# A change to a kernel

A Trainium2 kernel in raw Bass. Each change is traced through the code before it is run; then its result is given, and at the end why.

## The inputs

The reference program's inputs, by name, type and shape:

~~~text
L0_attn_hidden_states: float32 [4, 512, 512]
L0_attn_q_weight: float32 [512, 512]
L0_attn_q_scale: float32 [512]
L0_attn_k_weight: float32 [128, 512]
L0_attn_k_scale: float32 [128]
L0_attn_v_weight: float32 [128, 512]
L0_attn_v_scale: float32 [128]
L0_attn_o_weight: float32 [512, 512]
L0_attn_o_scale: float32 [512]
L0_ffn_w1: float32 [1792, 512]
L0_ffn_mean_w1: float32 [1792, 512]
L0_ffn_w2: float32 [512, 1792]
L0_ffn_mean_w2: float32 [512, 1792]
L0_ffn_w3: float32 [1792, 512]
L0_ffn_mean_w3: float32 [1792, 512]
~~~

## The kernel

This version passes the check below. Parts that the changes do not touch are left out, as marked.

~~~python
import numpy as np
import concourse.bass as bass
from concourse import mybir
from contextlib import ExitStack
FP32 = mybir.dt.float32
FP32R = mybir.dt.float32r
BF16 = mybir.dt.bfloat16
I32 = mybir.dt.int32
ALU = mybir.AluOpType
ACT = mybir.ActivationFunctionType
AX = mybir.AxisListType
P = 128
BATCH, SEQ, HID = 4, 512, 512
HEADS, KV_HEADS = 32, 8
HEAD_DIM = HID // HEADS
REP = HEADS // KV_HEADS
GROUPS = BATCH * KV_HEADS
INTER = 1792
KT = HID // P
TT = SEQ // P
NT = BATCH * TT
IT = INTER // P
QT, KTILE, VTILE, OT = 0, 4, 5, 6
WTILES = 10
# ... lines 25 to 27 left out
GUARD = 1e6
# ... lines 29 to 31 left out
def positive(eng, sem, value):
    if not isinstance(value, int) or value > 0:
        eng.wait_ge(sem, value)
def settle(eng):
    eng.nop(nofuse=True)
class Chain:
    def __init__(self, eng, sem):
        self.eng, self.sem, self.base, self.k, self.saved = eng, sem, 0, 0, 0
    def link(self, ins):
        ins.then_inc(self.sem, 1)
        self.k += 1
        self.eng.wait_ge(self.sem, self.base + self.k)
    def enter(self, i, per):
        self.saved, self.per = self.base + self.k, per
        self.base, self.k = self.saved + i * per, 0
    def leave(self, times):
        assert self.k == self.per, (self.k, self.per)
        self.base, self.k = self.saved + times * self.per, 0
def decoder_layer(nc, x, q_w, q_s, k_w, k_s, v_w, v_s, o_w, o_s, w1, m1, w2, m2, w3, m3, out):
    ctx = ExitStack()
    def sem(name):
        return ctx.enter_context(nc.semaphore(name))
    def sems(name, n):
        return [sem(f"{name}{i}") for i in range(n)]
    def region(scope):
        return lambda name, shape, dt=FP32: scope.enter_context(nc.sbuf_tensor(name, shape, dt))
    q_dram = nc.dram_tensor("q_parts", [GROUPS, 2, HEAD_DIM, REP, SEQ], FP32, kind="Internal").ap()
    k_dram = nc.dram_tensor("k_stack", [GROUPS, 4 * HEAD_DIM, SEQ], FP32, kind="Internal").ap()
    fac_dram = nc.dram_tensor("factors", [2, WTILES, P], FP32, kind="Internal").ap()
    att_dram = nc.dram_tensor("attended", [GROUPS // 4, TT, P, 4 * 64], FP32, kind="Internal").ap()
    x1_dram = nc.dram_tensor("residual", [NT, P, HID], FP32, kind="Internal").ap()
    keep = region(ctx)
    ident = keep("ident", [P, P])
# ... lines 65 to 79 stand in the diff
        scl = sb("scl", [P, WTILES])
        wstat = sb("wstat", [P, 6, WTILES])
        stats = sb("stats", [P, NT, 6])
# ... lines 83 to 89 stand in the diff
        q_hi = sb("q_hi", [P, 5, SEQ], FP32R)
# ... lines 91 to 98 stand in the diff
        k_slot = [sb(f"k_slot{s}", [STACK, SEQ], FP32R) for s in range(4)]
        v_slot = [sb(f"v_slot{s}", [P, TT, 32]) for s in range(2)]
        probs = [sb(f"probs{s}", [P, REP, SEQ]) for s in range(2)]
        nmx = [sb(f"nmx{s}", [P, REP * TT]) for s in range(2)]
        shift = [sb(f"shift{s}", [REP * TT, 2, P], FP32R) for s in range(2)]
# ... lines 104 to 129 stand in the diff
        mn = [sb(f"mn{p}", [P, 3, HID]) for p in range(2)]
        sg = [sb(f"sg{p}", [P, 3, HID]) for p in range(2)]
        dsum = sb("dsum", [P, 3, IT])
        dtot = sb("dtot", [P, 3])
# ... lines 134 to 149 stand in the diff
    w_in = sems("w_in", 3)
    scl_in = sem("scl_in")
# ... lines 152 to 157 left out
    fac_in = sem("fac_in")
# ... lines 159 to 161 left out
    xn_ok = sems("xn_ok", 2)
    xT_ok = sems("xT_ok", 2)
    xh_ok = sems("xh_ok", 2)
    xl_ok = sems("xl_ok", 2)
# ... lines 166 to 169 left out
    ql_ok = sem("ql_ok")
    part_out = sems("part_out", 5)
# ... lines 172 to 179 stand in the diff
    vs_ok = sem("vs_ok")
    s_mm = sem("s_mm")
# ... lines 182 to 185 left out
    shift_in = sems("shift_in", 4)
# ... lines 187 to 190 left out
    uT_ok = sem("uT_ok")
    rec_ok = sem("rec_ok")
# ... lines 193 to 198 stand in the diff
    o_mm = sem("o_mm")
# ... lines 200 to 236 stand in the diff
    @block.sync
    def _(sp):
        for b in range(BATCH):
            sp.dma_start(x_sb[:, b * TT:(b + 1) * TT, :],
                         x[b].rearrange("(t p) c -> p t c", p=P)).then_inc(x_in[b], 16)
        sp.wait_ge(wstat_ok, 3)
# ... lines 243 to 251 stand in the diff
                for m in range(5):
                    for part, (src, ready) in enumerate(((q_hi, qh_ok), (q_lo, ql_ok))):
                        sp.wait_ge(ready, 5 * b + m + 1)
                        if m < 4:
                            for half_tile in range(2):
                                g = 8 * b + 2 * m + half_tile
                                dst = q_dram[bass.ds(g, 1), part].rearrange("o d j t -> (o j) d t")
                                rows = src[64 * half_tile:64 * half_tile + 64, m, :].bitcast(FP32)
                                sp.dma_start(dst, rows).then_inc(part_out[m], 16)
                        else:
                            for copy in range(2):
                                r = (2 * part + copy) * HEAD_DIM
                                dst = k_dram[bass.ds(8 * b, 8), r:r + HEAD_DIM, :]
                                sp.dma_start(dst, src[:, m, :].bitcast(FP32)).then_inc(part_out[m], 16)
        for m in range(5):
            sp.wait_ge(part_out[m], BATCH * 64)
        sp.wait_ge(v_ok, BATCH)
        sp.wait_ge(slot_init, 14)
        def load_group(g, s):
# ... lines 271 to 274 left out
            sp.dma_start(k_slot[s][0:SHIFT_ROW].bitcast(FP32),
                         k_dram[bass.ds(g, 1)].rearrange("o r t -> (o r) t")).then_inc(slot_in[s], 16)
        def load_shift(g, s):
            for part, ready in enumerate((sh_hi, sh_lo)):
                sp.wait_ge(ready, g + 1)
                sp.dma_start(q_slot[s][SHIFT_ROW + part:SHIFT_ROW + part + 1].bitcast(FP32).rearrange("o j (t c) -> o (j t) c", c=P),
                             shift[s % 2][:, part, :].bitcast(FP32)).then_inc(shift_in[s], 16)
        def store_att(i, s):
            sp.wait_ge(att_ok, 4 * i + s + 1)
# ... lines 284 to 288 left out
        def sp_steps(i, first=False, last=False):
            for s in range(4):
                g = 4 * i + s
                if not (last and s > 0):
                    positive(sp, t_mm, 16 * g)
# ... lines 294 to 296 left out
                if not (first and s == 0):
                    store_att(*((i, s - 1) if s else (i - 1, 3)))
        sp_steps(0, first=True)
        with sp.Fori(1, GROUPS // 4 - 1) as i:
            sp_steps(i)
        sp_steps(GROUPS // 4 - 1, last=True)
# ... lines 303 to 317 stand in the diff
                    e = 2 * i + p
                    sp.wait_ge(tile_done[p], 3 * (lap * (IT // 2) + i))
                    for k, (w, m) in enumerate(((w1, m1), (w3, m3))):
                        sp.dma_start(wn[p][:, k, :], w[bass.ds(e * P, P), :]).then_inc(wn_in[p], 16)
                        sp.dma_start(mn[p][:, k, :], m[bass.ds(e * P, P), :]).then_inc(wn_in[p], 16)
                    for w, dst in ((w2, wn), (m2, mn)):
# ... lines 324 to 338 stand in the diff
        pool.wait_ge(const_ok, 1)
        nc.gpsimd.affine_select(out=ident[:], in_=ident[:], compare_op=ALU.not_equal, fill=1.0, base=0,
                                pattern=[[-1, P]], channel_multiplier=1).then_inc(const_ok, 1)
        pool.wait_ge(const_ok, 2)
        nc.gpsimd.tensor_copy(ident16[:], ident[:]).then_inc(const_ok, 1)
# ... lines 344 to 346 left out
        pool.wait_ge(stat_ch, 2 * NT + 1)
# ... lines 348 to 356 left out
        pool.wait_ge(v_ok, BATCH)
        for m in range(5):
            pool.wait_ge(part_out[m], BATCH * 64)
# ... lines 360 to 364 left out
        def fill_values(g, s):
            settle(pool)
            nc.gpsimd.tensor_copy(v_slot[s][:, :, 0:HEAD_DIM],
                                  v_sb[:, bass.ds(g, 1), :, :].rearrange("p o t d -> p (o t) d")).then_inc(vs_ok, 1)
# ... lines 369 to 371 left out
        def pool_steps(base, first=False, last=False):
# ... lines 373 to 383 left out
                        fill_values(g + 1, (s + 1) % 2)
        pool_steps(0, first=True)
# ... lines 386 to 412 stand in the diff
        for src, t0, tiles in ((q_s, QT, 4), (k_s, KTILE, 1), (v_s, VTILE, 1), (o_s, OT, 4)):
            act.dma_start(scl[:, t0:t0 + tiles], src.rearrange("(t p) -> p t", p=P),
                          allow_slow_non_contiguous=True).then_inc(scl_in, 16)
        act.wait_ge(wstat_ok, 1)
        for m in range(WTILES):
# ... lines 418 to 420 left out
        with act.Fori(0, 2) as i:
            for p in range(2):
                b = 2 * i + p
                for kt in range(KT):
# ... lines 425 to 427 left out
                    nc.scalar.activation(xh[p][:, kt, :], BANK[kt], ACT.Copy).then_inc(xh_ok[p], 1)
# ... lines 429 to 436 left out
        act.wait_ge(v_ok, BATCH)
        def act_steps(base, first=False, last=False):
# ... lines 439 to 449 left out
        def copy_u(g):
            act.wait_ge(pv_mm, 4 * g + 4)
            positive(act, uT_ok, g)
            nc.scalar.activation(u_sb[:], BANK[6], ACT.Copy).then_inc(u_ok, 1)
        act_steps(0, first=True)
        with act.Fori(1, GROUPS // 4 - 1) as i:
            act_steps(4 * i)
        act_steps(GROUPS - 4, last=True)
# ... lines 458 to 472 stand in the diff
                act.wait_ge(wT_mm[p], 3 * i)
                nc.scalar.activation(sg[p][:], wn[p][:], ACT.Sign).then_inc(sg_ok[p], 1)
            for p in range(2):
                for k, dst in enumerate((w1T, w3T, w2T)):
# ... lines 477 to 502 stand in the diff
            dve.wait_ge(w_in[n], (16, 32, 16)[n])
            chain.link(v.tensor_reduce(wstat[:, 0, t0:t0 + tiles], w_nat[:, t0:t0 + tiles, :], AX.X, ALU.add,
                                       apply_absolute_value=True))
        chain.link(v.tensor_scalar(wstat[:, 1, :], wstat[:, 0, :], 1.0 / HID, 1e-8, ALU.mult, ALU.max))
        v.reciprocal(wstat[:, 2, :], wstat[:, 1, :]).then_inc(wstat_ok, 1)
        dve.wait_ge(scl_in, 64)
        chain.link(v.tensor_tensor(wstat[:, 5, :], wstat[:, 1, :], scl[:], ALU.mult))
        v.tensor_scalar(wstat[:, 3, :], wstat[:, 5, :], -FLT_MAX, FLT_MAX, ALU.max, ALU.min).then_inc(wstat_ok, 1)
        chain.link(v.tensor_scalar(wstat[:, 0, :], wstat[:, 5, :], 0.0, 0.0, ALU.mult, ALU.is_equal))
        v.tensor_scalar(wstat[:, 4, :], wstat[:, 0, :], -1.0, 1.0, ALU.mult, ALU.add).then_inc(wstat_ok, 1)
        for t in range(NT):
            dve.wait_ge(x_in[t // TT], 16)
            v.bn_stats(stats[:, t, :], x_sb[:, t, :]).then_inc(stat_ch, 1)
        for t in range(NT):
            dve.wait_ge(stat_ch, NT)
            v.bn_aggr(mv[:, t, :], stats[:, t, :]).then_inc(stat_ch, 1)
        dve.wait_ge(stat_ch, 2 * NT)
        v.tensor_scalar(ve[:], mv[:, :, 1], EPS, None, ALU.add).then_inc(stat_ch, 1)
        for m in range(WTILES):
            dve.wait_ge(sgnT_ok, m + 1)
            dst = signs[:, :, m * P:(m + 1) * P] if m < OT else signs_o[:, :, (m - OT) * P:(m - OT + 1) * P]
# ... lines 524 to 530 stand in the diff
                dve.wait_ge(xT_ok[p], 4 * i)
                v.tensor_scalar(xn[p][:, t, :], x_sb[:, bass.ds(tile, 1), :].rearrange("p o c -> p (o c)"),
# ... lines 533 to 539 stand in the diff
                for kt in range(KT):
                    dve.wait_ge(xh_ok[p], 4 * i + kt + 1)
                    v.tensor_tensor(xl[p][:, kt, :], BANK[kt], xh[p][:, kt, :].bitcast(FP32),
                                    ALU.subtract).then_inc(xl_ok[p], 1)
            for p in range(2):
                b = 2 * i + p
                for m in range(5):
# ... lines 547 to 551 left out
                    v.tensor_scalar(g_alt[:], y, GUARD, -GUARD, ALU.min, ALU.max)
                    chain.link(v.tensor_scalar(g_mask[:], y, wstat[:, 4, m:m + 1], 0.0, ALU.mult, ALU.is_equal))
                    settle(dve)
# ... lines 555 to 572 stand in the diff
                last.then_inc(v_ok, 1)
            chain.leave(2)
        for m in range(5):
            dve.wait_ge(part_out[m], BATCH * 64)
# ... lines 577 to 589 left out
        def split_shift(g, s, reused):
# ... lines 591 to 593 left out
            src = BANK[7][0:REP * TT, 0:P]
            v.tensor_scalar(shift[s % 2][:, 0, :], src, -SHIFT_MAX, SHIFT_MAX, ALU.max, ALU.min).then_inc(sh_hi, 1)
            dve.wait_ge(sh_hi, g + 1)
            v.scalar_tensor_tensor(shift[s % 2][:, 1, :], src, -SHIFT_MAX, shift[s % 2][:, 0, :].bitcast(FP32),
                                   ALU.max, ALU.subtract).then_inc(sh_lo, 1)
        def normalise(g, s, reused):
# ... lines 600 to 605 left out
            v.tensor_tensor(att[s % 2][:].rearrange("p t (j d) -> p (t j) d", d=HEAD_DIM), u[:, :, 0:HEAD_DIM],
                            u_rec[:].unsqueeze(2).to_broadcast([P, REP * TT, HEAD_DIM]), ALU.mult
                            ).then_inc(att_ok, 1)
        def dve_steps(i, first=False, last=False):
# ... lines 610 to 628 left out
        dve_steps(0, first=True)
        with dve.Fori(1, GROUPS // 4 - 1) as i:
            dve_steps(i)
        dve_steps(GROUPS // 4 - 1, last=True)
# ... lines 633 to 673 stand in the diff
                v.tensor_reduce(dsum[:, :, bass.ds(2 * i + p, 1)], wn[p][:], AX.X, ALU.add,
                                apply_absolute_value=True).then_inc(tile_done[p], 3)
        for p in range(2):
            dve.wait_ge(tile_done[p], 3 * (IT // 2))
        v.tensor_reduce(dtot[:], dsum[:], AX.X, ALU.add).then_inc(dtot_ok, 1)
        dve.wait_ge(ctot_mm, 1)
        v.tensor_scalar(coeff[:], BANK[7][:, 0:3], 1.0 / (INTER * HID), None, ALU.mult).then_inc(coeff_ok, 1)
        dve.wait_ge(coeff_ok, 1)
        with dve.Fori(0, IT // 2) as i:
            for p in range(2):
                dve.wait_ge(sg_ok[p], i + 1)
# ... lines 685 to 718 stand in the diff
            pe.wait_ge(sgn_ok, m + 1)
            positive(pe, signs_ok, m - 3)
            for kt in range(KT):
                last = tr(BANK[m % 4].bitcast(BF16)[:, kt * P:(kt + 1) * P], w_sgn[:, m, kt * P:(kt + 1) * P], ident16[:])
            last.then_inc(sgnT_ok, 1)
        pe.wait_ge(signs_ok, WTILES)
        with pe.Fori(0, 2) as i:
# ... lines 726 to 732 left out
            for p in range(2):
# ... lines 734 to 742 left out
                pe.wait_ge(vy_ok, b)
# ... lines 744 to 750 left out
        pe.wait_ge(v_ok, BATCH)
# ... lines 752 to 763 left out
        def transpose_maxima(g, s, before):
            pe.wait_ge(s_max, 8 * g + 8)
            positive(pe, att_ok, before)
            tr(BANK[7][0:REP * TT, 0:P], nmx[s % 2][:], ident[:]).then_inc(mT_ok, 1)
# ... lines 768 to 789 left out
        def pe_steps(i, first=False, last=False):
            for s in range(4):
                g = 4 * i + s
                for kt in range(TT):
# ... lines 794 to 804 left out
                    if kt == 2 and last and s == 3:
                        pe.wait_ge(att_ok, g - 1)
# ... lines 807 to 812 left out
        pe_steps(0, first=True)
        with pe.Fori(1, GROUPS // 4 - 1) as i:
            pe_steps(i)
        pe_steps(GROUPS // 4 - 1, last=True)
# ... lines 817 to 846 stand in the diff
                for k in range(3):
                    pe.wait_ge(tile_done[p], 3 * (IT // 2) + 3 * i + k + 1)
                    for t in range(TT):
                        last = tr(BANK[3 * p + k][:, t * P:(t + 1) * P], sg[p][:, k, t * P:(t + 1) * P], ident[:])
                    last.then_inc(wT_mm[p], 1)
        for p in range(2):
            pe.wait_ge(wT_ok[p], 3 * (IT // 2))
        pe.wait_ge(coeff_ok, 1)
        def three(o, lhs_hi, lhs_lo, rhs_hi, rhs_lo, first, final):
# ... lines 856 to 890 stand in the diff
        "L0_ffn_w1", "L0_ffn_mean_w1", "L0_ffn_w2", "L0_ffn_mean_w2", "L0_ffn_w3", "L0_ffn_mean_w3"]
_OUTS = [((BATCH, SEQ, HID), "float32")]
# ... lines 893 to 909 left out
~~~

## The check

Each version is built for the chip and then run in the instruction-level simulator with its race detector on. The run must end, and the outputs must be finite and agree with the reference within bounds. A version can fail by a data race, a semaphore race, a deadlock, NaN or inf, wrong values, a read of memory that it has not written, or a refusal by the build. The simulator fills memory that was never written with NaN and refuses most reads of bytes that still belong to an earlier tile.

## Change 1, to the kernel above

~~~diff
--- before.py
+++ after.py
@@ -65,15 +65,14 @@
     ident16 = keep("ident16", [P, P], BF16)
     half = keep("minus_half", [P, NT])
     ones = keep("ones", [P, P])
-    x2T = keep("x2T", [P, NT, SEQ])
+    signs_o = keep("signs_o", [P, KT, HID], FP32R)
+    fac_row = keep("fac_row", [P, 2, WTILES - VTILE, P])
     until_c = ExitStack()
     mid = region(until_c)
-    signs_o = mid("signs_o", [P, KT, HID], FP32R)
-    fac_row = mid("fac_row", [P, 2, WTILES, P])
-    x_sb = mid("x_sb", [P, NT, HID])
     v_sb = mid("v_sb", [P, GROUPS, TT, HEAD_DIM])
     with ExitStack() as scope:
         sb = region(scope)
+        x_sb = sb("x_sb", [P, NT, HID])
         w_nat = sb("w_nat", [P, WTILES, HID])
         w_sgn = sb("w_sgn", [P, WTILES, HID], BF16)
         signs = sb("signs_qkv", [P, KT, BIT_IN], FP32R)
@@ -83,7 +82,7 @@
         mv = sb("mv", [P, NT, 2])
         ve = sb("ve", [P, NT])
         rstd = sb("rstd", [P, NT])
-        xn = [x2T[:, TT * p:TT * p + TT, :] for p in range(2)]
+        xn = [sb(f"xn{p}", [P, TT, HID]) for p in range(2)]
         xh = [sb(f"xh{p}", [P, KT, SEQ], FP32R) for p in range(2)]
         xl = [sb(f"xl{p}", [P, KT, SEQ], FP32R) for p in range(2)]
         yq = [w_nat[:, 5 * p:5 * p + 5, :] for p in range(2)]
@@ -91,8 +90,7 @@
         q_lo = sb("q_lo", [P, 5, SEQ], FP32R)
         g_mask = sb("g_mask", [P, SEQ], I32)
         g_alt = sb("g_alt", [P, SEQ])
-        vy = x2T[:, 2 * TT, :].rearrange("p (t c) -> p t c", c=P)
-        vz = sb("vz", [P, TT, P])
+        vy = sb("vy", [P, TT, P])
     with ExitStack() as scope:
         sb = region(scope)
         q_slot = [sb(f"q_slot{s}", [STACK, REP, SEQ], FP32R) for s in range(4)]
@@ -104,26 +102,24 @@
         u_sb = sb("u_sb", [P, SEQ])
         u_rec = sb("u_rec", [P, REP * TT])
         att = [sb(f"att{s}", [P, TT, 64]) for s in range(2)]
-    with ExitStack() as scope:
-        sb = region(scope)
-        an = [sb(f"an{p}", [P, TT, HID]) for p in range(1)]
-        ah = [sb(f"ah{p}", [P, KT, SEQ], FP32R) for p in range(1)]
-        al = [sb(f"al{p}", [P, KT, SEQ], FP32R) for p in range(1)]
-        oy = [sb(f"oy{p}", [P, SEQ]) for p in range(1)]
-        o_mask = sb("o_mask", [P, SEQ], I32)
-        o_alt = sb("o_alt", [P, SEQ])
-        oz = sb("oz", [P, SEQ])
-        x1 = sb("x1", [P, TT, HID])
-        st2 = sb("st2", [P, TT, 6])
-        mv2 = sb("mv2", [P, TT, 2])
-        ve2 = sb("ve2", [P, TT])
-        rstd2 = sb("rstd2", [P, TT])
-        xn2 = sb("xn2", [P, TT, HID])
     until_c.close()
     late = region(ctx)
     w1T = late("w1T", [P, IT, HID])
     w3T = late("w3T", [P, IT, HID])
     w2T = late("w2T", [P, IT, HID])
+    fxh = late("fxh", [P, KT, SEQ], FP32R)
+    fxl = late("fxl", [P, KT, SEQ], FP32R)
+    an = late("an", [P, TT, HID])
+    ah = late("ah", [P, KT, SEQ], FP32R)
+    al = late("al", [P, KT, SEQ], FP32R)
+    x1 = late("x1", [P, TT, HID])
+    oy = late("oy", [P, SEQ])
+    o_mask = late("o_mask", [P, SEQ], I32)
+    o_alt = late("o_alt", [P, SEQ])
+    st2 = late("st2", [P, TT, 6])
+    mv2 = late("mv2", [P, TT, 2])
+    ve2 = late("ve2", [P, TT])
+    rstd2 = late("rstd2", [P, TT])
     with ExitStack() as scope:
         sb = region(scope)
         wn = [sb(f"wn{p}", [P, 3, HID]) for p in range(2)]
@@ -134,16 +130,14 @@
         coeff = sb("coeff", [P, 3])
     with ExitStack() as scope:
         sb = region(scope)
-        wh = [sb(f"wh{p}", [P, 3, HID], FP32R) for p in range(2)]
-        wl = [sb(f"wl{p}", [P, 3, HID], FP32R) for p in range(2)]
-        fxh = sb("fxh", [P, KT, SEQ], FP32R)
-        fxl = sb("fxl", [P, KT, SEQ], FP32R)
-        gate = [sb(f"gate{p}", [P, SEQ]) for p in range(2)]
-        hid = [sb(f"hid{p}", [P, SEQ]) for p in range(2)]
+        wh = [sb(f"wh{p}", [P, 2, HID], FP32R) for p in range(2)]
+        wl = [sb(f"wl{p}", [P, 2, HID], FP32R) for p in range(2)]
+        dh = [sb(f"dh{p}", [P, HID], FP32R) for p in range(2)]
+        dl = [sb(f"dl{p}", [P, HID], FP32R) for p in range(2)]
+        gate = sb("gate", [P, SEQ])
         hh = [sb(f"hh{p}", [P, SEQ], FP32R) for p in range(2)]
         hl = [sb(f"hl{p}", [P, SEQ], FP32R) for p in range(2)]
-        x1r = sb("x1r", [P, TT, HID])
-        ob = [sb(f"ob{p}", [P, HID]) for p in range(2)]
+        res = [sb(f"res{p}", [P, HID]) for p in range(2)]
     psum = ctx.enter_context(nc.psum_tensor("psum", [P, 8, 512], FP32))
     BANK = [psum[:, i, :] for i in range(8)]
     x_in = sems("x_in", BATCH)
@@ -172,8 +166,6 @@
     v_mm = sems("v_mm", 2)
     vy_ok = sem("vy_ok")
     v_ok = sem("v_ok")
-    def w_source(m):
-        return {0: q_w, 1: q_w, 2: q_w, 3: q_w, 4: k_w, 5: v_w}.get(m, o_w)
     slot_in = sems("slot_in", 4)
     cleared = sem("cleared")
     slot_init = sem("slot_init")
@@ -193,6 +185,7 @@
     att_ok = sem("att_ok")
     att_out = sems("att_out", 2)
     an_in = sem("an_in")
+    x_again = sem("x_again")
     aT_ok = sem("aT_ok")
     ah_ok = sem("ah_ok")
     al_ok = sem("al_ok")
@@ -200,37 +193,41 @@
     oy_ok = sem("oy_ok")
     x1_ok = sem("x1_ok")
     x1_out = sem("x1_out")
+    c_ch = sem("c_ch")
     ve2_ok = sem("ve2_ok")
     rstd2_ok = sem("rstd2_ok")
     xn2_ok = sem("xn2_ok")
     x2T_mm = sem("x2T_mm")
-    x2T_ok = sem("x2T_ok")
-    c_ch = sem("c_ch")
+    fxh_ok = sem("fxh_ok")
+    fxl_ok = sem("fxl_ok")
     wn_in = sems("wn_in", 2)
     d_ok = sems("d_ok", 2)
+    tile_done = sems("tile_done", 2)
     dtot_ok = sem("dtot_ok")
     ctot_mm = sem("ctot_mm")
     coeff_ok = sem("coeff_ok")
     sg_ok = sems("sg_ok", 2)
-    tile_done = sems("tile_done", 2)
     wT_mm = sems("wT_mm", 2)
     wT_ok = sems("wT_ok", 2)
-    fxh_ok = sem("fxh_ok")
-    fxl_ok = sem("fxl_ok")
-    wh_a = sems("wh_a", 2)
-    wh_p = sems("wh_p", 2)
-    wl_ok = sems("wl_ok", 2)
-    g_mm = sems("g_mm", 2)
-    u_mm = sems("u_mm", 2)
-    silu_ok = sems("silu_ok", 2)
-    h_ok = sems("h_ok", 2)
-    hh_ok = sems("hh_ok", 2)
-    hl_ok = sems("hl_ok", 2)
-    d_mm = sems("d_mm", 2)
-    x1r_in = sem("x1r_in")
-    ob_ok = sem("ob_ok")
+    wh_ok = sem("wh_ok")
+    wl_ok = sem("wl_ok")
+    dh_ok = sem("dh_ok")
+    dl_ok = sem("dl_ok")
+    g_mm = sem("g_mm")
+    u_mm = sem("u_mm")
+    silu_ok = sem("silu_ok")
+    h_ok = sem("h_ok")
+    hh_ok = sem("hh_ok")
+    hl_ok = sem("hl_ok")
+    d_mm = sem("d_mm")
+    res_in = sems("res_in", 2)
+    res_ok = sem("res_ok")
     out_done = sems("out_done", 2)
     LAST_G = GROUPS - 1
+    GATE, UP, DOWN = 0, 1, 2
+    NORM_BANK = (6, 7, GATE, UP)
+    NORM_STEP = KT + TT
+    CREDIT = 2
     S_AHEAD = 14
     S_USES = GROUPS * 8
     block = ctx.enter_context(nc.Block())
@@ -243,9 +240,10 @@
         sp.dma_start(fac_dram.rearrange("a w p -> p a w"), wstat[:, 3:5, :],
                      allow_slow_non_contiguous=True).then_inc(fac_out, 16)
         sp.wait_ge(fac_out, 16)
-        sp.dma_start(fac_row[:].rearrange("p a w c -> p (a w c)"),
-                     fac_dram.rearrange("a w p -> (a w p)").unsqueeze(0).to_broadcast([P, 2 * WTILES * P])
-                     ).then_inc(fac_in, 16)
+        for a in range(2):
+            sp.dma_start(fac_row[:, a].rearrange("p w c -> p (w c)"),
+                         fac_dram[a, VTILE:].rearrange("w p -> (w p)").unsqueeze(0).to_broadcast([P, (WTILES - VTILE) * P])
+                         ).then_inc(fac_in, 16)
         with sp.Fori(0, 2) as i:
             for p in range(2):
                 b = 2 * i + p
@@ -303,15 +301,18 @@
         store_att(GROUPS // 4 - 1, 3)
         for s in range(2):
             sp.wait_ge(att_out[s], 16 * GROUPS // 2)
-        with sp.Fori(0, BATCH) as b:
-            sp.wait_ge(aT_ok, 4 * b)
+        def load_batch(b):
+            settle(sp)
             for part in range(2):
-                sp.dma_start(an[0][:, :, 256 * part:256 * part + 256],
+                sp.dma_start(an[:, :, 256 * part:256 * part + 256],
                              att_dram[bass.ds(2 * b + part, 1)].rearrange("o t p c -> (o p) t c")).then_inc(an_in, 16)
+            sp.dma_start(x1[:], x[bass.ds(b, 1)].rearrange("o (t p) c -> (o p) t c", p=P)).then_inc(x_again, 16)
+        def store_residual(b):
             sp.wait_ge(x1_ok, 4 * (b + 1))
+            settle(sp)
             sp.dma_start(x1_dram[bass.ds(4 * b, 4)].rearrange("t p c -> p t c"), x1[:]).then_inc(x1_out, 16)
-        sp.wait_ge(x2T_ok, NT)
-        sp.wait_ge(x1_out, 16 * BATCH)
+        load_batch(0)
+        store_residual(0)
         with sp.Fori(0, 2) as lap:
             with sp.Fori(0, IT // 2) as i:
                 for p in range(2):
@@ -324,15 +325,37 @@
                         sp.dma_start(dst[p][:, 2, :].rearrange("p (t c) -> p t c", c=P),
                                      w[:, bass.ds(e * P, P)].rearrange("(t p) c -> p t c", p=P)
                                      ).then_inc(wn_in[p], 16)
-        with sp.Fori(0, BATCH) as b:
-            sp.wait_ge(ob_ok, 4 * b)
-            sp.dma_start(x1r[:], x1_dram[bass.ds(4 * b, 4)].rearrange("t p c -> p t c")).then_inc(x1r_in, 16)
+        def finish_batch(b):
+            def load_res(t):
+                settle(sp)
+                sp.dma_start(res[t % 2][:], x1_dram[bass.ds(4 * b + t, 1)].rearrange("o p c -> (o p) c")
+                             ).then_inc(res_in[t % 2], 16)
+            sp.wait_ge(x1_out, 16 * (b + 1))
+            load_res(0)
+            load_res(1)
             for t in range(TT):
-                sp.wait_ge(ob_ok, 4 * b + t + 1)
+                sp.wait_ge(res_ok, 4 * b + t + 1)
+                settle(sp)
                 sp.dma_start(out[bass.ds(b, 1), t * P:(t + 1) * P, :].rearrange("o p c -> (o p) c"),
-                             ob[t % 2][:]).then_inc(out_done[t % 2], 16)
+                             res[t % 2][:]).then_inc(out_done[t % 2], 16)
+                if t < 2:
+                    sp.wait_ge(out_done[t % 2], 32 * b + 16)
+                    load_res(t + 2)
         for p in range(2):
-            sp.wait_ge(out_done[p], 16 * NT // 2)
+            sp.wait_ge(wT_mm[p], 3 * (IT // 2))
+        with sp.Fori(0, BATCH - 1) as b:
+            sp.wait_ge(x2T_mm, 4 * (b + 1))
+            sp.wait_ge(x1_out, 16 * (b + 1))
+            sp.wait_ge(xn2_ok, 4 * (b + 1))
+            load_batch(b + 1)
+            store_residual(b + 1)
+            finish_batch(b)
+            for p in range(2):
+                sp.wait_ge(out_done[p], 32 * (b + 1))
+                settle(sp)
+        finish_batch(BATCH - 1)
+        for p in range(2):
+            sp.wait_ge(out_done[p], 32 * BATCH)
     @block.gpsimd
     def _(pool):
         nc.gpsimd.memset(ident[:], 0.0).then_inc(const_ok, 1)
@@ -386,27 +409,36 @@
         with pool.Fori(1, GROUPS // 4 - 1) as i:
             pool_steps(4 * i)
         pool_steps(GROUPS - 4, last=True)
-        with pool.Fori(0, BATCH) as b:
+        def norm_factor(b):
             pool.wait_ge(ve2_ok, b + 1)
             nc.gpsimd.tensor_tensor(rstd2[:], ve2[:], half[:, 0:TT], ALU.pow).then_inc(rstd2_ok, 1)
+        norm_factor(0)
         with pool.Fori(0, 2) as lap:
             with pool.Fori(0, IT // 2) as i:
                 for p in range(2):
                     use = lap * (IT // 2) + i
                     pool.wait_ge(wn_in[p], 96 * (use + 1))
                     nc.gpsimd.tensor_tensor(wn[p][:], wn[p][:], mn[p][:], ALU.subtract).then_inc(d_ok[p], 1)
-        with pool.Fori(0, BATCH) as b:
-            with pool.Fori(0, IT // 2) as i:
-                for p in range(2):
-                    use = (IT // 2) * b + i
-                    pool.wait_ge(d_mm[p], use)
-                    pool.wait_ge(wT_ok[0], 3 * (IT // 2))
-                    pool.wait_ge(wT_ok[1], 3 * (IT // 2))
-                    settle(pool)
-                    nc.gpsimd.tensor_copy(wh[p][:, 2, :], w2T[:, bass.ds(2 * i + p, 1), :].rearrange("p o c -> p (o c)")
-                                          ).then_inc(wh_p[p], 1)
+        def split_down(b, e, src, parity):
+            n = IT * b + e
+            pool.wait_ge(d_mm, CREDIT + n - 1)
+            settle(pool)
+            nc.gpsimd.tensor_copy(dh[parity][:], w2T[:, bass.ds(src, 1), :].rearrange("p o c -> p (o c)")
+                                  ).then_inc(dh_ok, 1)
+        for p in range(2):
+            pool.wait_ge(wT_ok[p], 3 * (IT // 2))
+        with pool.Fori(0, BATCH - 1) as b:
+            for e in range(NORM_STEP + 1):
+                split_down(b, e, e, e % 2)
+            norm_factor(b + 1)
+            for e in range(NORM_STEP + 1, IT):
+                split_down(b, e, e, e % 2)
+        with pool.Fori(0, IT // 2) as i:
+            for p in range(2):
+                split_down(BATCH - 1, 2 * i + p, 2 * i + p, p)
     @block.scalar
     def _(act):
+        act.nop(nofuse=True).then_inc(silu_ok, CREDIT)
         for n, (src, t0, tiles) in enumerate(((q_w, QT, 4), (k_w, KTILE, 1), (v_w, VTILE, 1), (o_w, OT, 4))):
             act.dma_start(w_nat[:, t0:t0 + tiles, :], src.rearrange("(t p) c -> p t c", p=P)
                           ).then_inc(w_in[(0, 1, 1, 2)[n]], 16)
@@ -458,15 +490,18 @@
         copy_u(LAST_G)
         act.wait_ge(att_out[0], 16 * GROUPS // 2)
         act.wait_ge(att_out[1], 16 * GROUPS // 2)
-        with act.Fori(0, BATCH) as b:
-            for kt in range(KT):
-                act.wait_ge(aT_ok, 4 * b + kt + 1)
-                act.wait_ge(o_mm, 4 * b)
-                nc.scalar.activation(ah[0][:, kt, :], BANK[kt], ACT.Copy).then_inc(ah_ok, 1)
-            for kt in range(KT):
-                act.wait_ge(x2T_mm, 4 * b + kt + 1)
-                nc.scalar.activation(x2T[:, bass.ds(4 * b + kt, 1), :].rearrange("p o c -> p (o c)"), BANK[kt],
-                                     ACT.Copy).then_inc(x2T_ok, 1)
+        def hi_attended(b, kt):
+            act.wait_ge(aT_ok, 4 * b + kt + 1)
+            positive(act, o_mm, 4 * b)
+            nc.scalar.activation(ah[:, kt, :], BANK[6 + kt % 2], ACT.Copy).then_inc(ah_ok, 1)
+        def hi_norm(b, kt):
+            act.wait_ge(x2T_mm, 4 * b + kt + 1)
+            positive(act, u_mm, IT * b)
+            nc.scalar.activation(fxh[:, kt, :], BANK[NORM_BANK[kt]], ACT.Copy).then_inc(fxh_ok, 1)
+        for kt in range(KT):
+            hi_attended(0, kt)
+        for kt in range(KT):
+            hi_norm(0, kt)
         with act.Fori(0, IT // 2) as i:
             for p in range(2):
                 act.wait_ge(d_ok[p], IT // 2 + i + 1)
@@ -477,26 +512,43 @@
                     act.wait_ge(wT_mm[p], 3 * i + k + 1)
                     nc.scalar.activation(dst[:, bass.ds(2 * i + p, 1), :].rearrange("p o c -> p (o c)"),
                                          BANK[3 * p + k], ACT.Copy).then_inc(wT_ok[p], 1)
-        with act.Fori(0, BATCH) as b:
+        def hi_gate_up(n, src, parity):
+            if n is not None:
+                act.wait_ge(u_mm, n - 1)
+            for k, w in enumerate((w1T, w3T)):
+                nc.scalar.activation(wh[parity][:, k, :], w[:, bass.ds(src, 1), :].rearrange("p o c -> p (o c)"),
+                                     ACT.Copy).then_inc(wh_ok, 1)
+        def act_tile(b, e, nxt, p):
+            n = IT * b + e
+            act.wait_ge(g_mm, n + 1)
+            act.wait_ge(hl_ok, CREDIT + n)
+            nc.scalar.activation(gate[:], BANK[GATE], ACT.Silu).then_inc(silu_ok, 1)
+            act.wait_ge(h_ok, CREDIT + n + 1)
+            act.wait_ge(d_mm, CREDIT + n - 1)
+            nc.scalar.activation(hh[p][:], gate[:], ACT.Copy).then_inc(hh_ok, 1)
+            if nxt is not None:
+                hi_gate_up(n + 2, nxt, p)
+        for p in range(2):
+            act.wait_ge(wT_ok[p], 3 * (IT // 2))
+        for p in range(2):
+            hi_gate_up(None, p, p)
+        with act.Fori(0, BATCH - 1) as b:
+            for e in range(IT):
+                act_tile(b, e, (e + 2) % IT, e % 2)
+                if e < KT:
+                    hi_attended(b + 1, e)
             for kt in range(KT):
-                act.wait_ge(u_mm[0], (IT // 2) * b)
-                act.wait_ge(u_mm[1], (IT // 2) * b)
-                nc.scalar.activation(fxh[:, kt, :], x2T[:, bass.ds(4 * b + kt, 1), :].rearrange("p o c -> p (o c)"),
-                                     ACT.Copy).then_inc(fxh_ok, 1)
-            with act.Fori(0, IT // 2) as i:
-                for p in range(2):
-                    use = (IT // 2) * b + i
-                    act.wait_ge(d_mm[p], use)
-                    for k, src in enumerate((w1T, w3T)):
-                        nc.scalar.activation(wh[p][:, k, :], src[:, bass.ds(2 * i + p, 1), :].rearrange("p o c -> p (o c)"),
-                                             ACT.Copy).then_inc(wh_a[p], 1)
-                    act.wait_ge(g_mm[p], use + 1)
-                    act.wait_ge(h_ok[p], use)
-                    nc.scalar.activation(gate[p][:], BANK[p], ACT.Silu).then_inc(silu_ok[p], 1)
-                    act.wait_ge(h_ok[p], use + 1)
-                    nc.scalar.activation(hh[p][:], hid[p][:], ACT.Copy).then_inc(hh_ok[p], 1)
+                hi_norm(b + 1, kt)
+        with act.Fori(0, IT // 2 - 1) as i:
+            for p in range(2):
+                act_tile(BATCH - 1, 2 * i + p, 2 * i + p + 2, p)
+        for e in range(IT - 2, IT):
+            act_tile(BATCH - 1, e, None, e % 2)
     @block.vector
     def _(dve):
+        dve.nop(nofuse=True).then_inc(h_ok, CREDIT)
+        dve.nop(nofuse=True).then_inc(hl_ok, CREDIT)
+        dve.nop(nofuse=True).then_inc(res_ok, CREDIT)
         v = nc.vector
         chain = Chain(dve, dve_ch)
         for n, (t0, tiles) in enumerate(((QT, 4), (KTILE, 2), (OT, 4))):
@@ -524,7 +576,7 @@
             src = BANK[m % 4].bitcast(BF16)[:, 0:HID].rearrange("p (t c) -> p t c", c=P)
             v.tensor_copy(dst, src).then_inc(signs_ok, 1)
         dve.wait_ge(rstd_ok, 1)
-        dve.wait_ge(fac_in, 16)
+        dve.wait_ge(fac_in, 32)
         def norm(i, p):
             for t in range(TT):
                 tile = 4 * (2 * i + p) + t
@@ -533,7 +585,7 @@
                                 mv[:, bass.ds(tile, 1), 0:1].rearrange("p o c -> p (o c)"),
                                 rstd[:, bass.ds(tile, 1)], ALU.subtract, ALU.mult).then_inc(xn_ok[p], 1)
         with dve.Fori(0, 2) as i:
-            chain.enter(i, 2 * (5 + 3))
+            chain.enter(i, 2 * (5 + 2))
             for p in range(2):
                 norm(i, p)
             for p in range(2):
@@ -555,18 +607,17 @@
                     v.copy_predicated(g_alt[:], g_mask[:], y).then_inc(yg_ok, 1)
                     dve.wait_ge(qh_ok, 5 * b + m + 1)
                     v.tensor_tensor(q_lo[:, m, :], g_alt[:], q_hi[:, m, :].bitcast(FP32), ALU.subtract).then_inc(ql_ok, 1)
-                row = [fac_row[:, a, VTILE, :].unsqueeze(1).to_broadcast([P, TT, P]) for a in range(2)]
+                row = [fac_row[:, a, 0, :].unsqueeze(1).to_broadcast([P, TT, P]) for a in range(2)]
                 alt = g_alt[:].rearrange("p (t c) -> p t c", c=P)
                 mask = g_mask[:].rearrange("p (t c) -> p t c", c=P)
                 dve.wait_ge(v_mm[p], i + 1)
-                v.tensor_tensor(vy, BANK[7].rearrange("p (t c) -> p t c", c=P), row[0], ALU.mult).then_inc(vy_ok, 1)
+                v.tensor_tensor(vy[:], BANK[7].rearrange("p (t c) -> p t c", c=P), row[0], ALU.mult).then_inc(vy_ok, 1)
                 dve.wait_ge(vy_ok, b + 1)
                 dve.wait_ge(ql_ok, 5 * (b + 1))
-                v.tensor_scalar(alt, vy, GUARD, -GUARD, ALU.min, ALU.max)
-                chain.link(v.tensor_tensor(vz[:], vy, row[1], ALU.mult))
-                chain.link(v.tensor_scalar(mask, vz[:], 0.0, None, ALU.is_equal))
+                v.tensor_scalar(alt, vy[:], GUARD, -GUARD, ALU.min, ALU.max)
+                chain.link(v.scalar_tensor_tensor(mask, vy[:], 0.0, row[1], ALU.mult, ALU.is_equal))
                 settle(dve)
-                chain.link(v.copy_predicated(alt, mask, vy))
+                chain.link(v.copy_predicated(alt, mask, vy[:]))
                 for kv in range(KV_HEADS):
                     last = v.tensor_copy(v_sb[:, bass.ds(8 * b + kv, 1), :, :].rearrange("p o t d -> p (o t) d"),
                                          alt[:, :, kv * HEAD_DIM:(kv + 1) * HEAD_DIM])
@@ -633,41 +684,50 @@
         normalise(LAST_G, 3, 16 * (GROUPS // 2 - 1))
         for p in range(2):
             dve.wait_ge(att_out[p], 16 * GROUPS // 2)
-        with dve.Fori(0, BATCH) as b:
-            chain.enter(b, TT * 7 + 1)
-            for kt in range(KT):
-                dve.wait_ge(ah_ok, 4 * b + kt + 1)
-                v.tensor_tensor(al[0][:, kt, :], BANK[kt], ah[0][:, kt, :].bitcast(FP32), ALU.subtract
-                                ).then_inc(al_ok, 1)
-            row = [fac_row[:, a, OT:OT + 4, :].rearrange("p t c -> p (t c)") for a in range(2)]
-            for t in range(TT):
-                y = oy[0][:]
-                dve.wait_ge(o_mm, 4 * b + t + 1)
-                v.tensor_tensor(y, BANK[4 + t % 2], row[0], ALU.mult).then_inc(oy_ok, 1)
-                dve.wait_ge(oy_ok, 4 * b + t + 1)
-                chain.link(v.tensor_tensor(o_alt[:], y, y, ALU.is_equal))
-                chain.link(v.scalar_tensor_tensor(o_alt[:], o_alt[:], GUARD, y, ALU.mult, ALU.min))
-                chain.link(v.tensor_scalar(o_alt[:], o_alt[:], -GUARD, None, ALU.max))
-                chain.link(v.tensor_tensor(oz[:], y, row[1], ALU.mult))
-                chain.link(v.tensor_scalar(o_mask[:], oz[:], 0.0, None, ALU.is_equal))
-                settle(dve)
-                chain.link(v.copy_predicated(o_alt[:], o_mask[:], y))
-                dve.wait_ge(x1_out, 16 * b)
-                v.tensor_tensor(x1[:, t, :], x_sb[:, bass.ds(4 * b + t, 1), :].rearrange("p o c -> p (o c)"),
-                                o_alt[:], ALU.add).then_inc(x1_ok, 1)
-                dve.wait_ge(x1_ok, 4 * b + t + 1)
-                chain.link(v.bn_stats(st2[:, t, :], x1[:, t, :]))
+        def lo_attended(b, kt):
+            dve.wait_ge(ah_ok, 4 * b + kt + 1)
+            v.tensor_tensor(al[:, kt, :], BANK[6 + kt % 2], ah[:, kt, :].bitcast(FP32), ALU.subtract).then_inc(al_ok, 1)
+        def lo_norm(b, kt):
+            dve.wait_ge(fxh_ok, 4 * b + kt + 1)
+            v.tensor_tensor(fxl[:, kt, :], BANK[NORM_BANK[kt]], fxh[:, kt, :].bitcast(FP32), ALU.subtract
+                            ).then_inc(fxl_ok, 1)
+        def residual(b, t, chain):
+            row = [fac_row[:, a, OT - VTILE:OT - VTILE + KT, :].rearrange("p t c -> p (t c)") for a in range(2)]
+            y = oy[:]
+            dve.wait_ge(o_mm, 4 * b + t + 1)
+            v.tensor_tensor(y, BANK[6 + t % 2], row[0], ALU.mult).then_inc(oy_ok, 1)
+            dve.wait_ge(oy_ok, 4 * b + t + 1)
+            chain.link(v.tensor_tensor(o_alt[:], y, y, ALU.is_equal))
+            chain.link(v.scalar_tensor_tensor(o_alt[:], o_alt[:], GUARD, y, ALU.mult, ALU.min))
+            v.tensor_scalar(o_alt[:], o_alt[:], -GUARD, None, ALU.max)
+            chain.link(v.scalar_tensor_tensor(o_mask[:], y, 0.0, row[1], ALU.mult, ALU.is_equal))
+            settle(dve)
+            chain.link(v.copy_predicated(o_alt[:], o_mask[:], y))
+            if t == 0:
+                dve.wait_ge(x_again, 16 * (b + 1))
+            v.tensor_tensor(x1[:, t, :], x1[:, t, :], o_alt[:], ALU.add).then_inc(x1_ok, 1)
+            dve.wait_ge(x1_ok, 4 * b + t + 1)
+            chain.link(v.bn_stats(st2[:, t, :], x1[:, t, :]))
+        def second_norm(b, chain):
             settle(dve)
             for t in range(TT):
                 last = v.bn_aggr(mv2[:, t, :], st2[:, t, :])
             chain.link(last)
             v.tensor_scalar(ve2[:], mv2[:, :, 1], EPS, None, ALU.add).then_inc(ve2_ok, 1)
             dve.wait_ge(rstd2_ok, b + 1)
-            dve.wait_ge(x2T_mm, 4 * b)
+            dve.wait_ge(aT_ok, 4 * (b + 1))
             for t in range(TT):
-                v.tensor_scalar(xn2[:, t, :], x1[:, t, :], mv2[:, t, 0:1], rstd2[:, t:t + 1],
+                v.tensor_scalar(an[:, t, :], x1[:, t, :], mv2[:, t, 0:1], rstd2[:, t:t + 1],
                                 ALU.subtract, ALU.mult).then_inc(xn2_ok, 1)
-            chain.leave(BATCH)
+        per_batch = TT * 5 + 1
+        c_chain = Chain(dve, c_ch)
+        for kt in range(KT):
+            lo_attended(0, kt)
+        for t in range(TT):
+            residual(0, t, c_chain)
+        second_norm(0, c_chain)
+        for kt in range(KT):
+            lo_norm(0, kt)
         with dve.Fori(0, IT // 2) as i:
             for p in range(2):
                 dve.wait_ge(d_ok[p], i + 1)
@@ -685,34 +745,53 @@
                 for k in range(3):
                     v.scalar_tensor_tensor(sg[p][:, k, :], sg[p][:, k, :], coeff[:, k:k + 1], mn[p][:, k, :],
                                            ALU.mult, ALU.add).then_inc(tile_done[p], 1)
-        with dve.Fori(0, BATCH) as b:
+        def lo_gate_up(done, src, parity):
+            for k, w in enumerate((w1T, w3T)):
+                dve.wait_ge(wh_ok, done + k + 1)
+                v.tensor_tensor(wl[parity][:, k, :], w[:, bass.ds(src, 1), :].rearrange("p o c -> p (o c)"),
+                                wh[parity][:, k, :].bitcast(FP32), ALU.subtract).then_inc(wl_ok, 1)
+        def dve_tile(b, e, src, nxt, p):
+            n = IT * b + e
+            dve.wait_ge(silu_ok, CREDIT + n + 1)
+            dve.wait_ge(u_mm, n + 1)
+            v.tensor_tensor(gate[:], gate[:], BANK[UP], ALU.mult).then_inc(h_ok, 1)
+            dve.wait_ge(hh_ok, n + 1)
+            v.tensor_tensor(hl[p][:], gate[:], hh[p][:].bitcast(FP32), ALU.subtract).then_inc(hl_ok, 1)
+            dve.wait_ge(dh_ok, n + 1)
+            v.tensor_tensor(dl[p][:], w2T[:, bass.ds(src, 1), :].rearrange("p o c -> p (o c)"),
+                            dh[p][:].bitcast(FP32), ALU.subtract).then_inc(dl_ok, 1)
+            if nxt is not None:
+                lo_gate_up(2 * (n + 2), nxt, p)
+        def results(b):
+            dve.wait_ge(d_mm, CREDIT + IT * (b + 1))
+            for t in range(TT):
+                dve.wait_ge(res_in[t % 2], 32 * b + 16 * (t // 2 + 1))
+                v.tensor_tensor(res[t % 2][:], BANK[DOWN + t], res[t % 2][:], ALU.add).then_inc(res_ok, 1)
+        for p in range(2):
+            lo_gate_up(2 * p, p, p)
+        with dve.Fori(0, BATCH - 1) as b:
+            c_chain.enter(b, per_batch)
+            for e in range(IT):
+                dve_tile(b, e, e, (e + 2) % IT, e % 2)
+                if e < KT:
+                    lo_attended(b + 1, e)
+                elif e < KT + TT:
+                    residual(b + 1, e - KT, c_chain)
+                elif e == NORM_STEP:
+                    second_norm(b + 1, c_chain)
             for kt in range(KT):
-                dve.wait_ge(fxh_ok, 4 * b + kt + 1)
-                v.tensor_tensor(fxl[:, kt, :], x2T[:, bass.ds(4 * b + kt, 1), :].rearrange("p o c -> p (o c)"),
-                                fxh[:, kt, :].bitcast(FP32), ALU.subtract).then_inc(fxl_ok, 1)
-            with dve.Fori(0, IT // 2) as i:
-                for p in range(2):
-                    use = (IT // 2) * b + i
-                    for k, src in enumerate((w1T, w3T, w2T)):
-                        if k < 2:
-                            dve.wait_ge(wh_a[p], 2 * use + k + 1)
-                        else:
-                            dve.wait_ge(wh_p[p], use + 1)
-                        v.tensor_tensor(wl[p][:, k, :], src[:, bass.ds(2 * i + p, 1), :].rearrange("p o c -> p (o c)"),
-                                        wh[p][:, k, :].bitcast(FP32), ALU.subtract).then_inc(wl_ok[p], 1)
-                    dve.wait_ge(silu_ok[p], use + 1)
-                    dve.wait_ge(u_mm[p], use + 1)
-                    dve.wait_ge(hh_ok[p], use)
-                    v.tensor_tensor(hid[p][:], gate[p][:], BANK[2 + p], ALU.mult).then_inc(h_ok[p], 1)
-                    dve.wait_ge(hh_ok[p], use + 1)
-                    v.tensor_tensor(hl[p][:], hid[p][:], hh[p][:].bitcast(FP32), ALU.subtract).then_inc(hl_ok[p], 1)
-            for t in range(TT):
-                dve.wait_ge(d_mm[1], (IT // 2) * (b + 1))
-                dve.wait_ge(x1r_in, 16 * (b + 1))
-                dve.wait_ge(out_done[t % 2], 16 * (2 * b + t // 2))
-                v.tensor_tensor(ob[t % 2][:], BANK[4 + t], x1r[:, t, :], ALU.add).then_inc(ob_ok, 1)
+                lo_norm(b + 1, kt)
+            results(b)
+            c_chain.leave(BATCH - 1)
+        with dve.Fori(0, IT // 2 - 1) as i:
+            for p in range(2):
+                dve_tile(BATCH - 1, 2 * i + p, 2 * i + p, 2 * i + p + 2, p)
+        for e in range(IT - 2, IT):
+            dve_tile(BATCH - 1, e, e, None, e % 2)
+        results(BATCH - 1)
     @block.tensor
     def _(pe):
+        pe.nop(nofuse=True).then_inc(d_mm, CREDIT)
         mm, tr = nc.tensor.matmul, nc.tensor.transpose
         pe.wait_ge(const_ok, 5)
         for m in range(WTILES):
@@ -817,30 +896,45 @@
         weigh_values(LAST_G, 3, TT - 1)
         pe.wait_ge(att_ok, LAST_G)
         transpose_values(LAST_G, GROUPS)
-        with pe.Fori(0, BATCH) as b:
-            pe.wait_ge(an_in, 32 * (b + 1))
-            pe.wait_ge(x2T_ok, 4 * b)
-            pe.wait_ge(att_ok, GROUPS)
+        def transpose_attended(b, kt):
+            if kt == 0:
+                pe.wait_ge(an_in, 32 * (b + 1))
+                positive(pe, fxl_ok, 4 * b)
+            if kt >= 2:
+                pe.wait_ge(al_ok, 4 * b + kt - 1)
+            for t in range(TT):
+                last = tr(BANK[6 + kt % 2][:, t * P:(t + 1) * P], an[:, t, kt * P:(kt + 1) * P], ident[:])
+            last.then_inc(aT_ok, 1)
+        def project(b, t):
+            if t == 0:
+                pe.wait_ge(al_ok, 4 * (b + 1))
+            if t >= 2:
+                pe.wait_ge(oy_ok, 4 * b + t - 1)
             for kt in range(KT):
-                for t in range(TT):
-                    last = tr(BANK[kt][:, t * P:(t + 1) * P], an[0][:, t, kt * P:(kt + 1) * P], ident[:])
-                last.then_inc(aT_ok, 1)
-            pe.wait_ge(al_ok, 4 * (b + 1))
+                mm(BANK[6 + t % 2], ah[:, kt, t * P:(t + 1) * P], signs_o[:, kt, :], start=(kt == 0), stop=False)
+                last = mm(BANK[6 + t % 2], al[:, kt, t * P:(t + 1) * P], signs_o[:, kt, :],
+                          start=False, stop=(kt == KT - 1))
+            last.then_inc(o_mm, 1)
+        def transpose_norm(b, kt):
+            if kt == 0:
+                pe.wait_ge(xn2_ok, 4 * (b + 1))
+                pe.wait_ge(oy_ok, 4 * (b + 1))
+            if kt >= 2:
+                if not isinstance(b, int):
+                    pe.wait_ge((silu_ok, h_ok)[kt - 2], CREDIT + IT * b)
             for t in range(TT):
-                pe.wait_ge(oy_ok, 4 * b + max(t - 1, 0))
-                for kt in range(KT):
-                    mm(BANK[4 + t % 2], ah[0][:, kt, t * P:(t + 1) * P], signs_o[:, kt, :], start=(kt == 0), stop=False)
-                    last = mm(BANK[4 + t % 2], al[0][:, kt, t * P:(t + 1) * P], signs_o[:, kt, :],
-                              start=False, stop=(kt == KT - 1))
-                last.then_inc(o_mm, 1)
-            pe.wait_ge(xn2_ok, 4 * (b + 1))
-            for kt in range(KT):
-                for t in range(TT):
-                    last = tr(BANK[kt][:, t * P:(t + 1) * P], xn2[:, t, kt * P:(kt + 1) * P], ident[:])
-                last.then_inc(x2T_mm, 1)
+                last = tr(BANK[NORM_BANK[kt]][:, t * P:(t + 1) * P], an[:, t, kt * P:(kt + 1) * P], ident[:])
+            last.then_inc(x2T_mm, 1)
+        pe.wait_ge(att_ok, GROUPS)
+        for kt in range(KT):
+            transpose_attended(0, kt)
+        for t in range(TT):
+            project(0, t)
+        for kt in range(KT):
+            transpose_norm(0, kt)
         pe.wait_ge(dtot_ok, 1)
         mm(BANK[7][:, 0:3], ones[:], dtot[:], start=True, stop=True).then_inc(ctot_mm, 1)
-        pe.wait_ge(x2T_ok, NT)
+        pe.wait_ge(fxl_ok, KT)
         with pe.Fori(0, IT // 2) as i:
             for p in range(2):
                 pe.wait_ge(wT_ok[p], 3 * i)
@@ -856,35 +950,51 @@
             mm(o, lhs_hi, rhs_hi, start=first, stop=False)
             mm(o, lhs_hi, rhs_lo, start=False, stop=False)
             return mm(o, lhs_lo, rhs_hi, start=False, stop=final)
-        def gate_up(p, use):
-            for k, (b0, ok, done) in enumerate(((0, silu_ok, g_mm), (2, h_ok, u_mm))):
-                pe.wait_ge(wl_ok[p], 3 * use + k + 1)
-                pe.wait_ge(ok[p], use)
+        def gate_up(n, p, start=None):
+            for k, (bank, used, done) in enumerate(((GATE, silu_ok, g_mm), (UP, h_ok, u_mm))):
+                pe.wait_ge(wl_ok, 2 * n + k + 1)
+                pe.wait_ge(used, CREDIT + n)
                 for kt in range(KT):
                     c = slice(kt * P, (kt + 1) * P)
-                    last = three(BANK[b0 + p], wh[p][:, k, c], wl[p][:, k, c], fxh[:, kt, :], fxl[:, kt, :],
+                    last = three(BANK[bank], wh[p][:, k, c], wl[p][:, k, c], fxh[:, kt, :], fxl[:, kt, :],
                                  kt == 0, kt == KT - 1)
-                last.then_inc(done[p], 1)
-        def down(p, use, first, final):
-            pe.wait_ge(wl_ok[p], 3 * use + 3)
-            pe.wait_ge(hl_ok[p], use + 1)
+                last.then_inc(done, 1)
+        def down(n, p, first, final):
+            pe.wait_ge(dl_ok, n + 1)
+            pe.wait_ge(hl_ok, CREDIT + n + 1)
             for t in range(TT):
                 c = slice(t * P, (t + 1) * P)
-                last = three(BANK[4 + t], hh[p][:, c], hl[p][:, c], wh[p][:, 2, :], wl[p][:, 2, :], first, final)
-            last.then_inc(d_mm[p], 1)
-        with pe.Fori(0, BATCH) as b:
+                last = three(BANK[DOWN + t], hh[p][:, c], hl[p][:, c], dh[p][:], dl[p][:], first, final)
+            last.then_inc(d_mm, 1)
+        with pe.Fori(0, BATCH - 1) as b:
             pe.wait_ge(fxl_ok, 4 * (b + 1))
-            gate_up(0, (IT // 2) * b)
-            gate_up(1, (IT // 2) * b)
-            pe.wait_ge(ob_ok, 4 * b)
-            down(0, (IT // 2) * b, True, False)
-            with pe.Fori(1, IT // 2) as i:
-                use = (IT // 2) * b + i
-                gate_up(0, use)
-                down(1, use - 1, False, False)
-                gate_up(1, use)
-                down(0, use, False, False)
-            down(1, (IT // 2) * (b + 1) - 1, False, True)
+            for e in range(IT):
+                gate_up(IT * b + e, e % 2)
+                if e == 1:
+                    pe.wait_ge(res_ok, CREDIT + 4 * b)
+                if e > 0:
+                    down(IT * b + e - 1, (e - 1) % 2, e == 1, False)
+                if e < KT:
+                    transpose_attended(b + 1, e)
+                elif e < KT + TT:
+                    project(b + 1, e - KT)
+                elif e == IT - 2:
+                    for kt in range(2):
+                        transpose_norm(b + 1, kt)
+            for kt in range(2, KT):
+                transpose_norm(b + 1, kt)
+            down(IT * (b + 1) - 1, 1, False, True)
+        n = IT * (BATCH - 1)
+        pe.wait_ge(fxl_ok, 4 * BATCH)
+        gate_up(n, 0)
+        gate_up(n + 1, 1)
+        pe.wait_ge(res_ok, CREDIT + 4 * (BATCH - 1))
+        down(n, 0, True, False)
+        with pe.Fori(1, IT // 2) as i:
+            for p in range(2):
+                gate_up(n + 2 * i + p, p)
+                down(n + 2 * i + p - 1, 1 - p, False, False)
+        down(IT * BATCH - 1, 1, False, True)
     ctx.close()
 _INS = ["L0_attn_hidden_states", "L0_attn_q_weight", "L0_attn_q_scale", "L0_attn_k_weight", "L0_attn_k_scale",
         "L0_attn_v_weight", "L0_attn_v_scale", "L0_attn_o_weight", "L0_attn_o_scale",
~~~

### Trace

1. Hunks in the diff's order.
   - Layout: `signs_o` and a smaller `fac_row` (5 weight tiles) become permanent; `x_sb`, `xn`, `vy` move into the first scope; `x2T`, `vz`, `oz`, `xn2`, `x1r`, `ob`, `hid` go. `fxh`, `fxl`, `an`, `ah`, `al`, `x1`, `oy` and the statistics join `late`. The last scope now holds `wh`, `wl`, `dh`, `dl`, `gate`, `hh`, `hl`, `res`.
   - Semaphores: `x_again`, `dh_ok`, `dl_ok`, `res_in`, `res_ok` are new; several pairs become single. Constants `CREDIT = 2`, `NORM_BANK = (6, 7, 0, 1)`, `DOWN = 2`.
   - SP: two factor loads; `load_batch`, `store_residual`, `finish_batch`.
   - Pool: `norm_factor`, `split_down`. ACT: `hi_*`, `act_tile`, a crediting nop. DVE: three crediting nops, the mask rewritten, `residual`, `second_norm`, `dve_tile`, `results`. PE: a crediting nop, and the next batch's projection interleaved with the feed-forward tiles.

2. Space, in bytes per partition. Permanent: 512 + 256 + 64 + 512 + 8192 + 5120 = 14656. `late`: 86016 for the three weights, 49152 for six 8192-byte buffers, 6144 for `oy`, `o_mask`, `o_alt`, 160 for statistics, 141472 in all. The last scope is 38912, giving 195040, well below the roughly 208 KiB the Trainium skill's SBUF page leaves. The `wn` scope is a little smaller.

3. Factors. `fac_row[:, a]` takes `fac_dram[a, VTILE:]`, 640 elements, so index 0 is V and `OT - VTILE` = 1 begins the four O tiles. Two DMAs add 32 and DVE waits `fac_in` at 32. The shapes and the count agree.

4. Is the new mask the same function? Old: `y * row1 == 0`. New: `y * 0.0 == row1`. With a finite factor row1 is 0, so finite y gives true and inf gives NaN and false, as before. With a non-finite factor row1 is 1: finite y gives false, where old gave true only at y = 0, and there the clamped value is 0 too. The results match. Links fall to 2 in the V path (`5 + 2`) and to 5 per `residual` plus one, so `TT * 5 + 1` = 21. Batch 0 leaves k = 21 before `enter`, so the base continues correctly.

5. Overlays. Does `x_sb`, now under the attention slots, die in time? Its last reader is `norm` on DVE, before `v_ok`; Pool and SP both wait `v_ok` at `BATCH` before the printed slot loads. The slot memset lines are left out. `an` and `x1` lie over the old `xh`, `xl`, `q_hi`; SP has passed `part_out`, `v_ok` and `att_out`. `res` covers the end of `sg[1]`, `dsum`, `dtot` and `coeff`; SP waits `wT_mm[p]` at 21 first, which follows every read of those.

6. Batch 0 in PSUM. `transpose_attended(0, 2)` reuses bank 6 after `al_ok` 1, kt 3 reuses bank 7 after `al_ok` 2. `project(0, 2)` waits `oy_ok` 1. `transpose_norm(0, 0)` waits `oy_ok` 4. The `ctot` matmul on bank 7 waits `dtot_ok`, which DVE issues after `lo_norm`. Weight transposes into banks 0 to 5 wait `fxl_ok` 4. These banks are kept apart.

7. Main loop, n = 14b + e. `gate_up(n)` waits `silu_ok` and `h_ok` at 2 + n, with the credit included: n = 0 passes on the nops alone, n = 1 needs one real Silu. `act_tile` waits `hl_ok` at 2 + n before rewriting `gate`, and `d_mm` at 1 + n (real n − 1, so down n − 2 is done) before `hh[p]`. `hi_gate_up(n + 2)` waits `u_mm` n + 1, freeing `wh[p]`. `split_down` waits `d_mm` at 1 + n for `dh[parity]`. At e = 13 `(e + 2) % 14` is 1, and n + 2 runs into the next batch with its parity kept, 14 being even. Each of these thresholds reckons with the credit.

8. Interleaved norm. `transpose_norm(b + 1, 2)` takes bank 0 after `silu_ok` at 2 + 14(b + 1), kt 3 takes bank 1 after `h_ok` likewise, so tile 13 has been consumed. Pool reaches `norm_factor(b + 1)` after split 8, while DVE asks for it after tile 8; split 8 needs only down 6. No cycle appears there. `load_batch(b + 1)` waits `x2T_mm`, `x1_out` and `xn2_ok` at the finished batch, so `an` and `x1` are free.

9. The output path. Which waits on `res_ok` count the credit? DVE starts with `dve.nop(nofuse=True).then_inc(res_ok, CREDIT)`, so `res_ok` is 2 long before any result. PE's `pe.wait_ge(res_ok, CREDIT + 4 * b)` includes it. SP's `finish_batch` has `sp.wait_ge(res_ok, 4 * b + t + 1)`, which does not.

10. By hand, b = 0. SP passes `x1_out` 16, issues `load_res(0)` into `res[0]` and `load_res(1)` into `res[1]`. At t = 0 it asks for `res_ok` ≥ 1; the value is 2, so it passes at once. `settle(sp)` is only a nop, and the store of `res[0]` to `out` is issued straight after. No SP instruction waits `res_in`, so the store reads `res[0]` while the load may still be writing it. The Trainium skill's DMA page says that two DMAs through the same engine or queue are not ordered, and that only the completion semaphore gives order.

11. Does something else hold the store back? DVE's `results(0)` waits `d_mm` at 2 + 14, then `res_in[0]` 16, and adds into `res[0]`; only that add raises `res_ok` to 3. SP's t = 0 and t = 1 need 1 and 2, both credit. At t = 0 SP then waits `out_done[0]` 16 and issues `load_res(2)` over `res[0]`, which nothing orders against DVE's read and write for tile 0. At t = 2 it asks for 3, which is the add of tile 0, not of tile 2. For b = 1 the thresholds 5 to 8 lag the true 7 to 10 by two in the same way; b = 3 ends at 16 of 18. Every batch is affected.

12. Could an earlier fault come first? Up to `finish_batch(0)` steps 3 to 8 show ordered accesses and legal operands: GpSimd touches only SBUF in the printed changes, and each changed DVE operation has at most one PSUM tensor input. `res_ok` is raised by DVE alone, so the early wait has one incrementing engine and is no ambiguous semaphore. SP still proceeds, so no hang follows. Left alone, the stored data would also be wrong, for example the residual without the feed-forward sum or bytes from before the load, but the unordered accesses come first.

13. Weighing. The missing `CREDIT` in SP's `res_ok` wait leaves the load of `res[0]` and its store to `out` unordered on every schedule, and leaves DVE's add unordered with both. The forecast is a data race on `res`, with wrong output values as its consequence.

Verdict before the run: it fails with a data race (chance of passing: 4 in 100).

### Result

The version failed with a data race.

~~~text
RaceCondition: Single-core race (core 0)
READ(res0) without proper synchronization with prior op WRITE(res0) that updates res_in0 to 16, but this READ only waited on res_in0 >= 0. Both are SDMA packets (numbered per (queue, engine) ring, over the whole run, in the order their producers registered them): prior is packets on HWDGE queue of SP (qSPDynamicHW) engines 0,1,2,3,4,5,6,7,8,9,10,11,12,13,14,15 (#455 on engine 0); current is packets on HWDGE queue of SP (qSPDynamicHW) engines 0,1,2,3,4,5,6,7,8,9,10,11,12,13,14,15 (#457 on engine 0): same ring (engine 0), but no packet from #455 up to (not including) #457 carries DMB, and a bit  [cut]
Prior Instruction I-674 :  SP DMACopy out=[dt.float32@res0_set:[[512, 128], [1, 512]], R64[SP_bcreg0_lo:SP_bcreg0_hi]] in=[dt.float32@residual_set:R[SP_tmp_672][[512, 128], [1, 512]], R64[SP_bcreg0_lo:SP_bcreg0_hi]] queue=qSPDynamicHW mode=Copy oob_is_err=True cce_op=AluOpType.bypass single_packet=False ant_dge_precooked=True  update:S[res_in0]+=16
Current Instruction I-689 :  SP DMACopy out=[dt.float32@out_0_dram_set:R[SP_tmp_687][[512, 128], [1, 512]], R64[SP_bcreg1_lo:SP_bcreg1_hi]] in=[dt.float32@res0_set:[[512, 128], [1, 512]], R64[SP_bcreg1_lo:SP_bcreg1_hi]] queue=qSPDynamicHW mode=Copy oob_is_err=True cce_op=AluOpType.bypass single_packet=False ant_dge_precooked=True  update:S[out_done0]+=16
~~~

## Trying a fix

Steps 9 to 11 found it. The prior packet #455 is `load_res(0)`, which takes `res_in0` to 16; #457 is its store, which waited on `res_in0 >= 0`. The message is cut. SP's `res_ok` wait must include `CREDIT`; the other printed waits on credited semaphores do.

~~~diff
--- before.py
+++ after.py
@@ -335,5 +335,5 @@
             load_res(1)
             for t in range(TT):
-                sp.wait_ge(res_ok, 4 * b + t + 1)
+                sp.wait_ge(res_ok, CREDIT + 4 * b + t + 1)
                 settle(sp)
                 sp.dma_start(out[bass.ds(b, 1), t * P:(t + 1) * P, :].rearrange("o p c -> (o p) c"),
~~~

For b = 0 the store now needs `res_ok` 3, raised by the add that itself waited for `res_in[0]` 16. `load_res(2)` follows that store's completion, so it follows the add too. The last threshold is 18, which DVE reaches, and the loads for tiles 0 and 1 precede the first wait, so no cycle appears. No space changes. The remaining risk is a fault in later batches that the early stop hid. Chance of passing: 86 in 100.

The patched version passed the check.

The pass confirms the missing credit in SP's wait, and with it the counts up to 18 and the absence of a deadlock. It says nothing of a chip, since the patched version was not run on one. The patch cures the fault: load, add, store and reload now follow one another. It gives up only the early store, which was wrong. The single hunk was tested by itself, and the printed lines show no other place to mend.

## Why change 1 failed

The deciding rule is in the code: a wait that is to count real increments of a credited semaphore must add the credit. The Trainium skill's DMA page makes the reported pair a race, as step 10 says; a store issued before the add would be wrong even if the queue ordered the load and the store.

Before the change `ob_ok` had no credit, so `4 * b + t + 1` counted real results. The load and the store also used separate buffers, `x1r` and `ob`. The change joined them in `res` and kept the old threshold. A chip would be harmed: the store can send stale bytes or a row without the feed-forward sum.

The trace in hindsight. Step 9 decided it by comparing the waits on `res_ok` with DVE's credit, and step 10 follows the first trip to the load and store that the message names. Recounting finds one clause false. Step 13 says that DVE's add is left unordered with both the load of `res[0]` and its store, but `results` waits `res_in[0]` at 16 before that add, as step 11 itself says. The add therefore follows that load; it is unordered with the store and with the reload `load_res(2)`. Step 5 left the slot memset unjudged because its lines are left out. The second pair in step 11, `load_res(2)` against DVE's add, was not reported separately; the patched version does not have it, since the store must then follow the add.

To carry over. When a change gives a semaphore a starting credit, list every wait on it on every engine and check that each threshold that is to count real increments includes the credit. Where such a wait stands between two DMAs through one buffer, work out its first trip, since sharing a queue does not order a later read after an earlier write.
